# A change to a kernel

A Trainium2 kernel in raw Bass. Each change is traced through the code before it is run; then its result is given, and at the end why.

## The inputs

From the reference program:

~~~python
kernel_name = 'mk_conv_preact_d2_conv_nchw256_r2_3f93f1'
~~~

The reference program's inputs, by name, type and shape:

~~~text
x: float32 [2, 128, 32, 32]
L0_conv_Wq: float32 [8, 16, 16]
L0_conv_bq: float32 [8, 16]
L0_conv_Wk: float32 [8, 16, 16]
L0_conv_bk: float32 [8, 16]
L0_conv_Wv: float32 [8, 16, 16]
L0_conv_bv: float32 [8, 16]
L0_conv_Wp: float32 [8, 16, 16]
L0_conv_bp: float32 [8, 16]
L1_conv_conv_w: float32 [128, 1, 7, 7]
L1_conv_conv_b: float32 [128]
L1_conv_ln_g: float32 [128]
L1_conv_ln_b: float32 [128]
L1_conv_w1: float32 [128, 512]
L1_conv_b1: float32 [512]
L1_conv_w2: float32 [512, 128]
L1_conv_b2: float32 [128]
~~~

## The kernel

This version passes the check below. Parts that the changes do not touch are left out, as marked.

~~~python
from contextlib import ExitStack
import concourse.bass as bass
from concourse import mybir
F32 = mybir.dt.float32
BF16 = mybir.dt.bfloat16
ACT = mybir.ActivationFunctionType
ALU = mybir.AluOpType
AX = mybir.AxisListType
P = 128
B = 2
HEADS, D = 8, 16
SIDE = 32
N = SIDE * SIDE
T = B * HEADS
NT = N // P
HALF = N // 2
PARTS = 3
# ... lines 18 to 21 left out
SCALE = float(D) ** -0.5
VW = 32
PR = 4
KS = 7
PAD = KS // 2
WIDE = SIDE + 2 * PAD
PADDED = WIDE * WIDE
SHIFTS = 4
CG = P // SHIFTS
GROUPS = P // CG
SPAN = 2
# ... lines 33 to 41 stand in the diff
C_TAPS = C_MASK + CG
C_CONV = C_TAPS + TAPS
C_COLS = C_CONV + KS * KS
(V_BQ, V_BK, V_BP, V_CB, V_G, V_B, V_B2, V_B1) = range(C_COLS, C_COLS + 8)
C_END = V_B1 + FC
MIDDLE = T // 4 + 1
# ... lines 48 to 53 stand in the diff
        def sem(name):
            return ctx.enter_context(nc.semaphore(name))
        xs = sb("xs", [P, B, N])
        xn = sb("xn", [P, B, N])
        w = sb("w", [P, C_END])
        bv = sb("bv", [1, P])
# ... lines 60 to 62 left out
        ks = sb("ks", [P, T * N], BF16)
        va = sb("va", [P, T * NT * VW])
        pr = sb("pr", [P, PR, N])
# ... lines 66 to 73 left out
        ot = sb("ot", [P, NT, T * D])
        oc = sb("oc", [P, B, N])
        x1 = xs
        xpad = sb("xpad", [P, PADDED + SHIFTS])
        xr = sb("xr", [P, GROUPS, PADDED + SHIFTS])
# ... lines 79 to 86 stand in the diff
        warm = sb("warm", [P, HALF], BF16)
        b1s = sb("b1s", [P, FC])
        w1s = sb("w1s", [P, HID])
        w1g = sb("w1g", [P, HID])
        w2s = sb("w2s", [P, FC, P])
        ps = ctx.enter_context(nc.psum_tensor("ps", [P, 8, HALF], F32))
        sm = [ps[:, 2 * i:2 * i + 2, :].rearrange("p a n -> p (a n)") for i in range(2)]
        st = [ps[:, 4 + i, :] for i in range(2)]
        pv = ps[:, 6, :]
        mi = ps[:, 7, :]
# ... lines 97 to 99 left out
        acc = [spare[:, b * N:(b + 1) * N] for b in range(B)]
        acc_pool = spare[:, 2 * N:3 * N]
        product = spare[:, 3 * N:4 * N]
        y = [rest[:, b, :] for b in range(B)]
        whole = part[:, :, :, :].rearrange("p i n c -> p (i n c)").bitcast(F32)
        yc = [whole[:, b * N:(b + 1) * N] for b in range(B)]
# ... lines 106 to 117 stand in the diff
        ones = w[:, C_ONES:C_ONES + P]
        spreadm = ones
        def vec(c, n=1):
# ... lines 121 to 128 stand in the diff
            if full not in made:
                made[full] = sem(full)
            return made[full]
        s_ready = sem("s_ready")
        max_done = sem("max_done")
# ... lines 134 to 140 left out
        u_ready = sem("u_ready")
        ot_ready = sem("ot_ready")
        rd_ready = sem("rd_ready")
        ot_done = sem("ot_done")
        block = ctx.enter_context(nc.Block())
        def later(t, n):
# ... lines 147 to 154 stand in the diff
            nc.vector.bn_aggr(chan[:, :], stats[:, :]).then_inc(S("gn_chan"), 1)
            v.wait_ge(S("gn_mean"), n + 1)
            v.wait_ge(S("gn_chan"), n + 1)
            nc.vector.tensor_copy(mean[:, :], mi[:, 2 * n:2 * n + 1]).then_inc(S("gn_mean2"), 1)
            v.wait_ge(S("gn_mean2"), n + 1)
            nc.vector.tensor_tensor(dev[:, :], chan[:, 0:1], mean[:, :], ALU.subtract).then_inc(S("gn_dev"), 1)
            v.wait_ge(S("gn_dev"), n + 1)
            nc.vector.scalar_tensor_tensor(out=spread[:, :], in0=dev[:, :], scalar=dev[:, 0:1], in1=chan[:, 1:2],
                                           op0=ALU.mult, op1=ALU.add).then_inc(S("gn_spread"), 1)
# ... lines 164 to 173 stand in the diff
            nc.tensor.matmul(mi[:, 2 * n:2 * n + 1], group, chan[:, 0:1], start=True, stop=True).then_inc(S("gn_mean"), 1)
            t.wait_ge(S("gn_spread"), n + 1)
            nc.tensor.matmul(mi[:, 2 * n + 1:2 * n + 2], group, spread[:, :], start=True, stop=True)\
                .then_inc(S("gn_var"), 1)
        def gn_pool(g, n):
            ve, rs = gn_tiles[n][4:6]
            g.wait_ge(S("gn_ve"), n + 1)
            nc.gpsimd.tensor_tensor(rs[:, :], ve[:, :], power[:, 0:1], ALU.pow).then_inc(S("gn_rstd"), 1)
        @block.sync
        def _(sp):
# ... lines 184 to 189 left out
            def fetch_stack(b, lo, hi, done):
                for n in range(PARTS):
                    for i, (order, dst) in enumerate(((Q_ORDER, qs), (K_ORDER, ks))):
                        sp.wait_ge(S(f"sent{i}{n}", b), 16)
                        for g in range(STACK // D):
                            if order[g] == n:
                                sp.dma_start(
                                    dst[g * D:(g + 1) * D, (b * HEADS + lo) * N:(b * HEADS + hi) * N]
                                    .rearrange("d (h n) -> d h n", n=N),
                                    parts_dram[i, b, n, lo:hi].rearrange("h d n -> d h n")).then_inc(done, 16)
            sp.dma_start(xs[:, 0, :], x[0]).then_inc(S("x", 0), 16)
            sp.dma_start(w[:, :], wpack).then_inc(S("w"), 16)
            sp.dma_start(xs[:, 1, :], x[1]).then_inc(S("x", 1), 16)
            sp.dma_start(bv[:, :], bvrow).then_inc(S("bv"), 16)
            sp.dma_start(ks[STACK:ROWS, :], ones3).then_inc(S("kones"), 16)
            send_parts(0)
            fetch_stack(0, 0, 2, S("stack_first"))
            fetch_stack(0, 2, HEADS, S("stack", 0))
            sp.dma_start(w1s[:, :], w1).then_inc(S("w12"), 16)
            sp.dma_start(w2s[:, :, :], w2.rearrange("(f p) c -> p f c", p=P)).then_inc(S("w12"), 16)
            def row_max(s, r):
# ... lines 211 to 235 stand in the diff
            nc.gpsimd.memset(zeros[:, :], 0.0).then_inc(S("power"), 1)
            nc.gpsimd.memset(warm[:, :], 0.0).then_inc(S("warm"), 1)
# ... lines 238 to 240 left out
            g.wait_ge(S("power"), 2)
            g.wait_ge(S("w"), 16)
            nc.gpsimd.tensor_copy(idb[:, :], ident).then_inc(S("idb"), 1)
            for b in range(B):
                gn_pool(g, b)
            nc.gpsimd.memset(xpad[:, :], 0.0).then_inc(S("xpad0"), 1)
# ... lines 247 to 250 left out
            def split_max(s, r):
                if later(s, 2):
                    g.wait_ge(mt_ready, s - 1)
                g.wait_ge(max_done, NT * s + NT)
                hi, mid, lo = (mparts[:, r, n * NT:(n + 1) * NT] for n in range(PARTS))
                nc.gpsimd.tensor_tensor(hi, zeros[:, :], mx[:, r, :], ALU.subtract).then_inc(m_step, 1)
                g.wait_ge(m_step, 5 * s + 1)
                nc.gpsimd.tensor_tensor(mres[:, r, :], mx[:, r, :], hi, ALU.add).then_inc(m_step, 1)
                g.wait_ge(m_step, 5 * s + 2)
                nc.gpsimd.tensor_tensor(mid, zeros[:, :], mres[:, r, :], ALU.subtract).then_inc(m_step, 1)
                g.wait_ge(m_step, 5 * s + 3)
                nc.gpsimd.tensor_tensor(mlast[:, r, :], mres[:, r, :], mid, ALU.add).then_inc(m_step, 1)
                g.wait_ge(m_step, 5 * s + 4)
# ... lines 264 to 302 stand in the diff
            nc.scalar.activation(loaded[:, :], zeros[:, 0:1], ACT.Exp).then_inc(S("loaded"), 1)
            a.wait_ge(S("w"), 16)
            a.wait_ge(S("va0"), 2)
            for b in range(B):
                for i in range(2):
# ... lines 308 to 310 left out
                    nc.scalar.activation(part[:, i, 0, :], sm[i], ACT.Identity, bias=vec(V_BQ + i)).then_inc(S(f"part{i}0", b), 1)
                a.wait_ge(S("projv", b), 1)
                for c in range(2):
                    for j in range(4):
                        last = nc.scalar.activation(
# ... lines 316 to 318 left out
                last.then_inc(S("va", b), 1)
            def copy_max(s, r):
# ... lines 321 to 323 left out
                nc.scalar.activation(mrows[:, r, :], mt, ACT.Copy).then_inc(mt_done, 1)
            def copy_u(t, r):
                a.wait_ge(pv_done, NT * t + NT)
# ... lines 327 to 334 stand in the diff
                            a.wait_ge(pv_done, NT * t + (j - PR + 1))
                        nc.scalar.activation(pr[:, j % PR, c * HALF:(c + 1) * HALF], st[c], ACT.Exp,
                                             scale=SCALE).then_inc(exp_done, 1)
                    if j == 0 and later(t, 1):
                        copy_u(t - 1, 1 - r)
                    if j == 3 and not last:
                        copy_max(t + 1, 1 - r)
            def finish(b):
                a.wait_ge(S("ot_T", b), 1)
                nc.scalar.activation(oc[:, b, :], sm[0], ACT.Copy).then_inc(S("oc", b), 1)
            copy_max(0, 0)
            head(0, 0)
            head(1, 1)
            with a.Fori(1, MIDDLE) as pair:
                head(2 * pair, 0)
                head(2 * pair + 1, 1)
# ... lines 351 to 371 stand in the diff
                for i in range(2):
                    v.wait_ge(S(f"proj{i}", b), 1)
                    v.wait_ge(S(f"part{i}0", b), 1)
                    nc.vector.scalar_tensor_tensor(out=rest[:, i, :], in0=sm[i], scalar=vec(V_BQ + i),
                                                   in1=part[:, i, 0, :], op0=ALU.add, op1=ALU.subtract)\
                        .then_inc(S(f"rest{i}", b), 1)
            def split_parts(b):
# ... lines 379 to 383 left out
                for i in range(2):
                    v.wait_ge(S(f"part{i}1", b), 1)
                    if b:
                        v.wait_ge(S(f"sent{i}2", b - 1), 16)
# ... lines 388 to 397 stand in the diff
                if i == 0 and later(s, 2):
                    v.wait_ge(m_step, 5 * s - 5)
                nc.vector.tensor_reduce(mx[:, r, i:i + 1], sm[i % 2], AX.X, ALU.max).then_inc(max_done, 1)
            def normalise(t, r):
                v.wait_ge(ot_ready, t + 1)
                nc.vector.reciprocal(rden[:, r, :, :], otp[:, :, :, D]).then_inc(rd_ready, 1)
                v.wait_ge(rd_ready, t + 1)
                nc.vector.tensor_tensor(
                    ot[:, :, bass.ds(t * D, D)].rearrange("p (q k) d -> p q k d", k=2),
                    otp[:, :, :, 0:D],
                    rden[:, r, :, :].rearrange("p q (k a) -> p q k a", a=1).broadcast_to([P, 4, 2, D]), ALU.mult).then_inc(ot_done, 1)
            def head(t, r, ahead=True):
                for i in range(NT):
                    if ahead:
                        maxima(t + 2, r, i)
                    if i == 5 and later(t, 1):
                        normalise(t - 1, 1 - r)
            def finish(b):
                v.wait_ge(S("projp", b), 1)
                nc.vector.scalar_tensor_tensor(out=x1[:, b, :], in0=sm[1], scalar=vec(V_BP), in1=xs[:, b, :],
# ... lines 418 to 452 stand in the diff
                maxima(1, 1, i)
            split_parts(1)
            head(0, 0)
            head(1, 1)
            with v.Fori(1, MIDDLE) as pair:
                head(2 * pair, 0)
                head(2 * pair + 1, 1)
            finish(0)
            for t in range(2 * MIDDLE, 2 * MIDDLE + 2):
                head(t, t % 2)
# ... lines 463 to 511 stand in the diff
                t_.wait_ge(S("xn", b), 1)
# ... lines 513 to 517 left out
                for i in range(2):
                    for c in range(2):
                        last = nc.tensor.matmul(sm[i][:, c * HALF:(c + 1) * HALF], vec(C_WQ + i * P, P),
                                                xn[:, b, c * HALF:(c + 1) * HALF], start=True, stop=True)
                    last.then_inc(S(f"proj{i}", b), 1)
                t_.wait_ge(S("bv"), 16)
                for j in range(NT):
                    o = st[j // 4][:, (j % 4) * P:(j % 4 + 1) * P]
                    nc.tensor.matmul(o, xn[:, b, j * P:(j + 1) * P], vec(C_WV, P), start=True, stop=False)
                    last = nc.tensor.matmul(o, ones[0:1, :], bv[:, :], start=False, stop=True)
# ... lines 528 to 539 left out
            def scores(s, i):
                if not (isinstance(s, int) and NT * s + i < 2):
                    t_.wait_ge(max_done, NT * s + (i - 1))
                for c in range(2):
                    last = nc.tensor.matmul(sm[i % 2][:, c * HALF:(c + 1) * HALF],
# ... lines 545 to 554 left out
            def turn_u(t, r):
                t_.wait_ge(u_ready, t + 1)
                t_.wait_ge(mt_done, T if isinstance(t, int) and t >= T - 2 else t + 3)
                if later(t, 1):
                    t_.wait_ge(ot_done, t)
                for i in range(2):
                    last = nc.tensor.transpose(mi[:, OT_AT + i * P:OT_AT + (i + 1) * P],
                                               u[:, r, i * P:(i + 1) * P], ident)
                last.then_inc(ot_ready, 1)
# ... lines 564 to 570 left out
            def times_v(t, r, j):
                if j == 0:
                    if later(t, 1):
                        t_.wait_ge(u_ready, t)
                t_.wait_ge(exp_done, 2 * NT * t + (2 * j + 2))
                for q in range(4):
                    last = nc.tensor.matmul(pv[q * VW:(q + 1) * VW, 0:2 * P], va[:, (t * NT + j) * VW:(t * NT + j + 1) * VW],
# ... lines 578 to 584 stand in the diff
                    scores_t(t, j)
                    if j:
                        times_v(t, r, j - 1)
                    if j == 2 and not last:
                        turn_max(t + 1, 1 - r)
                    if j == 5 and later(t, 1):
# ... lines 591 to 596 stand in the diff
                t_.wait_ge(max_done, NT * T if b else NT * (2 * MIDDLE + 2))
                for i in range(NT):
                    last = nc.tensor.transpose(
                        sm[0][:, i * P:(i + 1) * P],
                        ot[:, i, b * P:(b + 1) * P], ident)
                last.then_inc(S("ot_T", b), 1)
                t_.wait_ge(S("oc", b), 1)
                for c in range(2):
                    last = nc.tensor.matmul(sm[1][:, c * HALF:(c + 1) * HALF], vec(C_WP, P),
                                            oc[:, b, c * HALF:(c + 1) * HALF], start=True, stop=True)
                last.then_inc(S("projp", b), 1)
# ... lines 608 to 626 left out
            finish(0)
            t_.wait_ge(S("x1", 0), 1)
            for t in range(2 * MIDDLE, 2 * MIDDLE + 2):
                head(t, t % 2)
            gn_pe(t_, B)
# ... lines 632 to 727 stand in the diff
    import concourse.bacc as bacc
# ... lines 729 to 738 left out
    centre = (eye - np.full((P, P), 1.0 / P, f32)).astype(f32)
# ... lines 740 to 769 left out
~~~

## The check

Each version is built for the chip and then run in the instruction-level simulator with its race detector on. The run must end, and the outputs must be finite and agree with the reference within bounds. A version can fail by a data race, a semaphore race, a deadlock, NaN or inf, wrong values, a read of memory that it has not written, or a refusal by the build. The simulator fills memory that was never written with NaN and refuses most reads of bytes that still belong to an earlier tile.

## Change 1, to the kernel above

~~~diff
--- before.py
+++ after.py
@@ -33,9 +33,11 @@
 TAPS = GROUPS * KS * SPAN
 HID = 4 * P
 FC = HID // P
-PE_ROWS = (4, 3)
-DVE_ROWS = (2, 3)
-POOL_ROWS = (1, 1)
+PE_ROWS = (4, 4)
+DVE_TAPS = (13, 14)
+POOL_TAPS = tuple(KS * KS - KS * PE_ROWS[b] - DVE_TAPS[b] for b in range(B))
+PIECES = ((0, 0, N), (1, 0, HALF), (1, HALF, N))
+TOP = SIDE // 2 + PAD
 GN_EPS = 1e-5
 LN_EPS = 1e-6
 (C_WQ, C_WK, C_WV, C_WP, C_ID, C_CENTRE, C_GROUP, C_MEAN, C_ONES, C_MASK) = range(0, 10 * P, P)
@@ -48,6 +50,7 @@
 OT_AT = 128
 def build(nc, x, wpack, bvrow, ones3, w1, w2, out):
     parts_dram = nc.dram_tensor("parts_dram", (2, B, PARTS, HEADS, D, N), BF16, kind="Internal").ap()
+    pad_dram = nc.dram_tensor("pad_dram", (B, P, PADDED + SHIFTS), F32, kind="Internal").ap()
     with ExitStack() as ctx:
         def sb(name, shape, dt=F32):
             return ctx.enter_context(nc.sbuf_tensor(name, shape, dt))
@@ -79,8 +82,8 @@
         wt = sb("wt", [P, TAPS, CG])
         gn_tiles = [[sb(f"gn{k}_{n}", [P, m]) for n, m in (("stats", 12), ("chan", 2), ("dev", 1), ("spread", 1), ("vareps", 1), ("rstd", 1), ("mean", 1))]
                     for k in range(2 * B)]
-        vareps = sb("vareps", [P, B, NT])
-        rstd = sb("rstd", [P, B, NT])
+        vareps = sb("vareps", [P, len(PIECES), NT])
+        rstd = sb("rstd", [P, len(PIECES), NT])
         zeros = sb("zeros", [P, NT])
         power = sb("power", [P, NT])
         loaded = sb("loaded", [P, 1])
@@ -106,12 +109,18 @@
         sq = y
         yn = xn
         diag = whole[:, B * N:(B + 1) * N]
-        hid = pr
+        hid = [ks[:, 0:HEADS * N].bitcast(F32).rearrange("p (f n) -> p f n", f=FC), pr]
         fin = [oc[:, b, :] for b in range(B)]
         lower = ps[:, 4:6, :].rearrange("p a n -> p (a n)")
-        conv_out = [sm[0], lower]
-        scale_out = [sm[0], lower]
+        conv_out = sm[0]
+        centred = sm[1]
         mlp_out = lower
+        def var_out(k):
+            return sm[0][:, 0:NT] if k == 0 else pv[:, NT * k:NT * k + tiles(k)]
+        def scale_out(k):
+            return sm[1] if k == 0 else mi
+        def tiles(k):
+            return (PIECES[k][2] - PIECES[k][1]) // P
         ident = w[:, C_ID:C_ID + P]
         centre = w[:, C_CENTRE:C_CENTRE + P]
         group = w[:, C_GROUP:C_GROUP + P]
@@ -121,8 +130,13 @@
             return w[:, c:c + n]
         def image(tile):
             return tile.rearrange("p (a c) -> p a c", c=SIDE)
-        def window(dy, dx):
-            return xpad[:, 0:PADDED].rearrange("p (a c) -> p a c", c=WIDE)[:, dy:dy + SIDE, dx:dx + SIDE]
+        def window(k, tap):
+            _, lo, hi = PIECES[k]
+            dy, dx = tap // KS, tap % KS
+            return xpad[:, 0:PADDED].rearrange("p (a c) -> p a c", c=WIDE)[
+                :, lo // SIDE + dy:hi // SIDE + dy, dx:dx + SIDE]
+        def weight(tap):
+            return w[:, C_CONV + tap:C_CONV + tap + 1]
         made = {}
         def S(name, b=None):
             full = name if b is None else f"{name}_{b}"
@@ -147,8 +161,8 @@
             return not isinstance(t, int) or t >= n
         def gn_dve(v, n, source, arrived, dest, done):
             stats, chan, dev, spread, ve, rs, mean = gn_tiles[n]
-            v.wait_ge(*arrived)
             for c in range(2):
+                v.wait_ge(*arrived(c))
                 nc.vector.bn_stats(stats[:, 6 * c:6 * c + 6],
                                    source[:, c * HALF:(c + 1) * HALF]).then_inc(S("gn_stats"), 1)
             v.wait_ge(S("gn_stats"), 2 * n + 2)
@@ -164,10 +178,14 @@
             v.wait_ge(S("gn_var"), n + 1)
             nc.vector.tensor_scalar(ve[:, :], mi[:, 2 * n + 1:2 * n + 2], GN_EPS, None, ALU.add).then_inc(S("gn_ve"), 1)
             v.wait_ge(S("gn_rstd"), n + 1)
-            if len(dest.shape) == 3:
-                source = source.rearrange("p (a c) -> p a c", c=SIDE)
-            nc.vector.tensor_scalar(dest, source, mean[:, 0:1], rs[:, 0:1],
-                                    ALU.subtract, ALU.mult).then_inc(done, 1)
+            if len(dest.shape) == 2:
+                nc.vector.tensor_scalar(dest, source, mean[:, 0:1], rs[:, 0:1],
+                                        ALU.subtract, ALU.mult).then_inc(done, 1)
+            else:
+                for c in range(2):
+                    rows = slice(c * SIDE // 2, (c + 1) * SIDE // 2)
+                    nc.vector.tensor_scalar(dest[:, rows, :], image(source)[:, rows, :], mean[:, 0:1], rs[:, 0:1],
+                                            ALU.subtract, ALU.mult).then_inc(done, 1)
         def gn_pe(t, n):
             _, chan, _, spread, _, _, _ = gn_tiles[n]
             t.wait_ge(S("gn_chan"), n + 1)
@@ -211,25 +229,38 @@
                 sp.wait_ge(mt_done, s + 1)
                 sp.dma_start(qs[STACK:ROWS, bass.ds(s * N, N)].rearrange("r (i p) -> r i p", p=P),
                              mrows[:, r, :]).then_inc(s_mrow[r], 16)
+            def replicate(b):
+                ends = (0, TOP * WIDE, (SIDE + PE_ROWS[b] - 1) * WIDE)
+                for h in range(2):
+                    lo, hi = ends[h], ends[h + 1]
+                    sp.wait_ge(S("xpad", b), h + 1)
+                    sp.dma_start(pad_dram[b, :, lo + h * (SHIFTS - 1):hi + SHIFTS - 1],
+                                 xpad[:, lo + h * (SHIFTS - 1):hi + SHIFTS - 1]).then_inc(S(f"pad_sent{h}", b), 16)
+                for h in range(2):
+                    lo, hi = ends[h], ends[h + 1]
+                    sp.wait_ge(S(f"pad_sent{h}", b), 16)
+                    if b:
+                        sp.wait_ge(S("conv0", b - 1), 1)
+                        sp.wait_ge(S("conv1", b - 1), 1)
+                    for s in range(SHIFTS):
+                        sp.dma_start(xr[s * CG:(s + 1) * CG, :, lo:hi],
+                                     pad_dram[b, :, lo + s:hi + s].rearrange("(g c) n -> c g n", c=CG))\
+                            .then_inc(S(f"rep{h}", b), 16)
             row_max(0, 0)
             row_max(1, 1)
             send_parts(1)
             fetch_stack(1, 0, HEADS, S("stack", 1))
-            with sp.Fori(1, T // 2) as pair:
+            with sp.Fori(1, T // 2 - 1) as pair:
                 row_max(2 * pair, 0)
                 row_max(2 * pair + 1, 1)
-            for b in range(B):
-                sp.wait_ge(S("xpad", b), 1)
-                if b:
-                    sp.wait_ge(S("conv", b - 1), 1)
-                for g in range(GROUPS):
-                    for s in range(SHIFTS):
-                        sp.dma_start(xr[s * CG:(s + 1) * CG, g, 0:PADDED],
-                                     xpad[g * CG:(g + 1) * CG, s:s + PADDED]).then_inc(S("rep", b), 16)
-            for b in range(B):
-                sp.wait_ge(S("fin", b), 1)
-                sp.dma_start(out[b], fin[b]).then_inc(S("out"), 16)
-            sp.wait_ge(S("out"), 16 * B)
+            replicate(0)
+            for s in range(T - 2, T):
+                row_max(s, s % 2)
+            replicate(1)
+            for k, (b, lo, hi) in enumerate(PIECES):
+                sp.wait_ge(S("fin", k), 1)
+                sp.dma_start(out[b][:, lo:hi], fin[b][:, lo:hi]).then_inc(S("out"), 16)
+            sp.wait_ge(S("out"), 16 * len(PIECES))
         @block.gpsimd
         def _(g):
             nc.gpsimd.memset(power[:, :], -0.5).then_inc(S("power"), 1)
@@ -264,39 +295,47 @@
                 nc.gpsimd.tensor_tensor(lo, zeros[:, :], mlast[:, r, :], ALU.subtract).then_inc(m_step, 1)
             split_max(0, 0)
             split_max(1, 1)
-            made_taps = []
-            def conv_taps(b, n):
-                first = KS - POOL_ROWS[b]
-                for k in range(len(made_taps), min(len(made_taps) + n, POOL_ROWS[b] * KS)):
-                    dy, dx = first + k // KS, k % KS
-                    weight = w[:, C_CONV + dy * KS + dx:C_CONV + dy * KS + dx + 1]
+            def conv_taps(lo, hi):
+                for k in range(lo, min(hi, POOL_TAPS[0])):
+                    tap = KS * PE_ROWS[0] + DVE_TAPS[0] + k
                     if k == 0:
-                        g.wait_ge(S("xpad", b), 1)
-                        if b:
-                            g.wait_ge(S("acc", b - 1), 1)
-                        nc.gpsimd.tensor_scalar(image(acc_pool), window(dy, dx), weight, 0.0, ALU.mult, ALU.add)\
-                            .then_inc(S("pool_tap", b), 1)
+                        g.wait_ge(S("xpad", 0), 2)
+                        nc.gpsimd.tensor_scalar(image(acc_pool), window(0, tap), weight(tap), 0.0, ALU.mult, ALU.add)\
+                            .then_inc(S("pool_tap", 0), 1)
                     else:
-                        g.wait_ge(S("pool_tap", b), k)
-                        nc.gpsimd.tensor_scalar(image(product), window(dy, dx), weight, 0.0, ALU.mult, ALU.add)\
-                            .then_inc(S("pool_product", b), 1)
-                        g.wait_ge(S("pool_product", b), k)
-                        nc.gpsimd.tensor_tensor(acc_pool, acc_pool, product, ALU.add).then_inc(S("pool_tap", b), 1)
-                    made_taps.append(k)
+                        g.wait_ge(S("pool_tap", 0), k)
+                        nc.gpsimd.tensor_scalar(image(product), window(0, tap), weight(tap), 0.0, ALU.mult, ALU.add)\
+                            .then_inc(S("pool_product"), 1)
+                        g.wait_ge(S("pool_product"), k)
+                        nc.gpsimd.tensor_tensor(acc_pool, acc_pool, product, ALU.add).then_inc(S("pool_tap", 0), 1)
+            def add_products(h, lo, hi):
+                for k in range(max(lo, 1), min(hi, POOL_TAPS[1])):
+                    m = (POOL_TAPS[1] - 1) * h + k - 1
+                    g.wait_ge(S("act_product"), POOL_TAPS[1] * h + k + 1)
+                    if m:
+                        g.wait_ge(S("pool_tap", 1), m)
+                    half = acc_pool[:, h * HALF:(h + 1) * HALF]
+                    nc.gpsimd.tensor_tensor(half, half, product[:, m % 2 * HALF:(m % 2 + 1) * HALF], ALU.add)\
+                        .then_inc(S("pool_tap", 1), 1)
+            def ln_pow(k):
+                g.wait_ge(S("ln_ve", k), 1)
+                nc.gpsimd.tensor_tensor(rstd[:, k, 0:tiles(k)], vareps[:, k, 0:tiles(k)], power[:, 0:tiles(k)],
+                                        ALU.pow).then_inc(S("ln_rstd", k), 1)
             with g.Fori(1, MIDDLE + 2) as pair:
                 split_max(2 * pair, 0)
                 split_max(2 * pair + 1, 1)
             gn_pool(g, B)
             for s in (T - 2, T - 1):
                 split_max(s, s % 2)
-                conv_taps(0, 2)
-            conv_taps(0, KS * KS)
+                conv_taps(2 * (s - T + 2), 2 * (s - T + 3))
+            conv_taps(4, POOL_TAPS[0])
+            ln_pow(0)
             gn_pool(g, B + 1)
-            made_taps.clear()
-            conv_taps(1, KS * KS)
-            for b in range(B):
-                g.wait_ge(S("ln_ve", b), 1)
-                nc.gpsimd.tensor_tensor(rstd[:, b, :], vareps[:, b, :], power[:, :], ALU.pow).then_inc(S("ln_rstd", b), 1)
+            add_products(0, 0, POOL_TAPS[1])
+            add_products(1, 0, 4)
+            ln_pow(1)
+            add_products(1, 4, POOL_TAPS[1])
+            ln_pow(2)
         @block.scalar
         def _(a):
             a.wait_ge(S("power"), 2)
@@ -327,8 +366,10 @@
                 if later(t, 2):
                     a.wait_ge(ot_ready, t - 1)
                 nc.scalar.activation(u[:, r, :], pv[:, 0:2 * P], ACT.Copy).then_inc(u_ready, 1)
-            def head(t, r, last=False):
+            def head(t, r, last=False, middle=None):
                 for j in range(NT):
+                    if j == 4 and middle:
+                        middle()
                     for c in range(2):
                         a.wait_ge(st_ready, 2 * NT * t + (2 * j + c + 1))
                         if c == 0 and not (isinstance(t, int) and NT * t + j < PR):
@@ -351,21 +392,45 @@
             finish(0)
             for t in range(2 * MIDDLE, T - 2):
                 head(t, t % 2)
+            def ln_square(k):
+                b, lo, hi = PIECES[k]
+                a.wait_ge(S("centred", k), 1)
+                nc.scalar.activation(sq[b][:, lo:hi], centred[:, lo:hi], ACT.Square).then_inc(S("sq", k), 1)
+                nc.scalar.activation(yc[b][:, lo:hi], centred[:, lo:hi], ACT.Copy).then_inc(S("yc", k), 1)
+            def gelus(k):
+                b, lo, hi = PIECES[k]
+                for f in range(FC):
+                    a.wait_ge(S("hid"), FC * k + f + 1)
+                    a.wait_ge(S("b1"), 1)
+                    nc.scalar.activation(hid[b][:, f, lo:hi], sm[f % 2][:, lo:hi], ACT.Gelu,
+                                         bias=b1s[:, f:f + 1]).then_inc(S("gelu"), 1)
+            def products(h, lo, hi):
+                for k in range(lo, min(hi, POOL_TAPS[1])):
+                    tap = KS * PE_ROWS[1] + DVE_TAPS[1] + k
+                    a.wait_ge(S("xpad", 1), 2)
+                    a.wait_ge(S("acc", 0), 1)
+                    if k == 0:
+                        dest = acc_pool[:, h * HALF:(h + 1) * HALF]
+                    else:
+                        m = (POOL_TAPS[1] - 1) * h + k - 1
+                        if m >= 2:
+                            a.wait_ge(S("pool_tap", 1), m - 1)
+                        dest = product[:, m % 2 * HALF:(m % 2 + 1) * HALF]
+                    nc.scalar.activation(image(dest), window(1 + h, tap), ACT.Copy, scale=weight(tap))\
+                        .then_inc(S("act_product"), 1)
             head(T - 2, 0)
-            head(T - 1, 1, last=True)
+            head(T - 1, 1, last=True, middle=lambda: ln_square(0))
             copy_u(T - 1, 1)
-            finish(1)
-            for b in range(B):
-                a.wait_ge(S("centred", b), 1)
-                nc.scalar.activation(sq[b], sm[1], ACT.Square).then_inc(S("sq", b), 1)
-                nc.scalar.activation(yc[b], sm[1], ACT.Copy).then_inc(S("yc", b), 1)
-            for b in range(B):
-                for f in range(FC):
-                    a.wait_ge(S("hid"), FC * b + f + 1)
-                    if b:
-                        a.wait_ge(S("mlp", 0), 1)
-                    a.wait_ge(S("b1"), 1)
-                    nc.scalar.activation(hid[:, f, :], sm[f % 2], ACT.Gelu, bias=b1s[:, f:f + 1]).then_inc(S("gelu"), 1)
+            a.wait_ge(S("ot_T", 1), 1)
+            nc.scalar.activation(oc[:, 1, 0:HALF], lower[:, 0:HALF], ACT.Copy).then_inc(S("oc", 1), 1)
+            gelus(0)
+            products(0, 0, POOL_TAPS[1])
+            products(1, 0, 4)
+            ln_square(1)
+            products(1, 4, POOL_TAPS[1])
+            gelus(1)
+            ln_square(2)
+            gelus(2)
         @block.vector
         def _(v):
             def split_rest(b):
@@ -388,10 +453,10 @@
                     nc.vector.tensor_tensor(part[:, i, 2, :], rest[:, i, :], part[:, i, 1, :], ALU.subtract)\
                         .then_inc(S(f"part{i}2", b), 1)
             v.wait_ge(S("w"), 16)
-            gn_dve(v, 0, xs[:, 0, :], (S("x", 0), 16), xn[:, 0, :], S("xn", 0))
+            gn_dve(v, 0, xs[:, 0, :], lambda c: (S("x", 0), 16), xn[:, 0, :], S("xn", 0))
             split_rest(0)
             split_parts(0)
-            gn_dve(v, 1, xs[:, 1, :], (S("x", 1), 16), xn[:, 1, :], S("xn", 1))
+            gn_dve(v, 1, xs[:, 1, :], lambda c: (S("x", 1), 16), xn[:, 1, :], S("xn", 1))
             split_rest(1)
             def maxima(s, r, i):
                 v.wait_ge(s_ready, NT * s + (i + 1))
@@ -418,35 +483,63 @@
                                                op0=ALU.add, op1=ALU.add).then_inc(S("x1", b), 1)
             def norm_mid(b):
                 if b:
-                    v.wait_ge(S("rep", b - 1), 16 * GROUPS * SHIFTS)
-                    v.wait_ge(S("pool_tap", b - 1), POOL_ROWS[b - 1] * KS)
+                    for h in range(2):
+                        v.wait_ge(S(f"pad_sent{h}", b - 1), 16)
+                    v.wait_ge(S("pool_tap", b - 1), POOL_TAPS[b - 1])
                 v.wait_ge(S("xpad0"), 1)
                 inner = xpad[:, 0:PADDED].rearrange("p (a c) -> p a c", c=WIDE)[:, PAD:PAD + SIDE, PAD:PAD + SIDE]
-                gn_dve(v, B + b, x1[:, b, :], (S("x1", b), 1), inner, S("xpad", b))
-            made_taps = []
-            def conv_taps(b, n):
-                for k in range(len(made_taps), min(len(made_taps) + n, DVE_ROWS[b] * KS)):
-                    dy, dx = PE_ROWS[b] + k // KS, k % KS
-                    weight = w[:, C_CONV + dy * KS + dx:C_CONV + dy * KS + dx + 1]
-                    if k == 0:
-                        v.wait_ge(S("xpad", b), 1)
+                gn_dve(v, B + b, x1[:, b, :], lambda c: (S("x1", b), c + 1 if b else 1), inner, S("xpad", b))
+            def conv_taps(k, lo, hi=None):
+                b, first, end = PIECES[k]
+                before = DVE_TAPS[b] * (k - b)
+                sums = image(acc[b][:, first:end])
+                for n in range(lo, DVE_TAPS[b] if hi is None else min(hi, DVE_TAPS[b])):
+                    tap = KS * PE_ROWS[b] + n
+                    if n == 0:
+                        v.wait_ge(S("xpad", b), 2)
                         if b == 0:
                             v.wait_ge(st_ready, 2 * NT * (HEADS + 1))
-                        nc.vector.tensor_scalar(image(acc[b]), window(dy, dx), weight, vec(V_CB), ALU.mult, ALU.add)\
+                        nc.vector.tensor_scalar(sums, window(k, tap), weight(tap), vec(V_CB), ALU.mult, ALU.add)\
                             .then_inc(S("dve_tap", b), 1)
                     else:
-                        v.wait_ge(S("dve_tap", b), k)
-                        nc.vector.scalar_tensor_tensor(out=image(acc[b]), in0=window(dy, dx), scalar=weight,
-                                                       in1=image(acc[b]), op0=ALU.mult, op1=ALU.add)\
-                            .then_inc(S("dve_tap", b), 1)
-                    made_taps.append(k)
-            def conv_sum(b):
-                v.wait_ge(S("dve_tap", b), DVE_ROWS[b] * KS)
-                v.wait_ge(S("pool_tap", b), POOL_ROWS[b] * KS)
-                nc.vector.tensor_tensor(acc[b], acc[b], acc_pool, ALU.add).then_inc(S("acc", b), 1)
-                v.wait_ge(S("acc", b), 1)
-                v.wait_ge(S("conv", b), 1)
-                nc.vector.tensor_tensor(y[b], conv_out[b], acc[b], ALU.add).then_inc(S("y", b), 1)
+                        v.wait_ge(S("dve_tap", b), before + n)
+                        nc.vector.scalar_tensor_tensor(out=sums, in0=window(k, tap), scalar=weight(tap), in1=sums,
+                                                       op0=ALU.mult, op1=ALU.add).then_inc(S("dve_tap", b), 1)
+            def conv_sum(k):
+                b, lo, hi = PIECES[k]
+                v.wait_ge(S("dve_tap", b), DVE_TAPS[b] * (k - b + 1))
+                v.wait_ge(S("pool_tap", b), (POOL_TAPS[b] - b) * (k - b + 1))
+                nc.vector.tensor_tensor(acc[b][:, lo:hi], acc[b][:, lo:hi], acc_pool[:, lo:hi], ALU.add)\
+                    .then_inc(S("acc", k), 1)
+                v.wait_ge(S("acc", k), 1)
+                v.wait_ge(S(f"conv{lo // HALF}", b), 1)
+                v.wait_ge(S(f"conv{hi // HALF - 1}", b), 1)
+                nc.vector.tensor_tensor(y[b][:, lo:hi], conv_out[:, lo:hi], acc[b][:, lo:hi], ALU.add)\
+                    .then_inc(S("y", k), 1)
+            def ln_root(k):
+                v.wait_ge(S("ln_var", k), 1)
+                nc.vector.tensor_scalar(vareps[:, k, 0:tiles(k)], var_out(k), LN_EPS, None, ALU.add)\
+                    .then_inc(S("ln_ve", k), 1)
+            def ln_diag(k):
+                v.wait_ge(S("ln_rstd", k), 1)
+                if k:
+                    v.wait_ge(S("scale", k - 1), 1)
+                nc.vector.tensor_tensor(
+                    diag[:, 0:tiles(k) * P].rearrange("p (i c) -> p i c", c=P),
+                    ident.rearrange("p (a c) -> p a c", a=1).broadcast_to([P, tiles(k), P]),
+                    rstd[:, k, 0:tiles(k)].rearrange("p (i a) -> p i a", a=1).broadcast_to([P, tiles(k), P]), ALU.mult)\
+                    .then_inc(S("diag", k), 1)
+            def ln_apply(k):
+                b, lo, hi = PIECES[k]
+                v.wait_ge(S("scale", k), 1)
+                v.wait_ge(S("yc", k), 1)
+                nc.vector.tensor_tensor(yn[:, b, lo:hi], yc[b][:, lo:hi], scale_out(k)[:, 0:hi - lo], ALU.mult)\
+                    .then_inc(S("yn", k), 1)
+            def output(k):
+                b, lo, hi = PIECES[k]
+                v.wait_ge(S("mlp", k), 1)
+                nc.vector.scalar_tensor_tensor(out=fin[b][:, lo:hi], in0=mlp_out[:, lo:hi], scalar=vec(V_B2),
+                                               in1=x1[:, b, lo:hi], op0=ALU.add, op1=ALU.add).then_inc(S("fin", k), 1)
             for i in range(NT):
                 maxima(0, 0, i)
             for i in range(NT):
@@ -463,49 +556,44 @@
             norm_mid(0)
             for t in range(2 * MIDDLE + 2, T - 2):
                 head(t, t % 2)
-            conv_taps(0, KS)
-            head(T - 2, 0, ahead=False)
-            conv_taps(0, KS)
-            head(T - 1, 1, ahead=False)
-            conv_taps(0, KS * KS)
-            normalise(T - 1, 1)
             v.wait_ge(S("w12"), 32)
             nc.vector.tensor_scalar(w1g[:, :], w1s[:, :], vec(V_G), None, ALU.mult).then_inc(S("w1g"), 1)
+            conv_taps(0, 0, 3)
             v.wait_ge(S("lnb"), 1)
-            nc.vector.tensor_tensor(b1s[:, :], pv[:, 0:FC], vec(V_B1, FC), ALU.add).then_inc(S("b1"), 1)
-            def ln_root(b):
-                v.wait_ge(S("ln_var", b), 1)
-                nc.vector.tensor_scalar(vareps[:, b, :], pv[:, 32 + NT * b:32 + NT * b + NT], LN_EPS, None, ALU.add)\
-                    .then_inc(S("ln_ve", b), 1)
-                v.wait_ge(S("ln_ve", b), 1)
-                v.wait_ge(S("ln_rstd", b), 1)
-                if b:
-                    v.wait_ge(S("scale", b - 1), 1)
-                nc.vector.tensor_tensor(
-                    diag.rearrange("p (i c) -> p i c", c=P),
-                    ident.rearrange("p (a c) -> p a c", a=1).broadcast_to([P, NT, P]),
-                    rstd[:, b, :].rearrange("p (i a) -> p i a", a=1).broadcast_to([P, NT, P]), ALU.mult)\
-                    .then_inc(S("diag", b), 1)
-            def ln_apply(b):
-                v.wait_ge(S("scale", b), 1)
-                v.wait_ge(S("yc", b), 1)
-                nc.vector.tensor_tensor(yn[:, b, :], yc[b], scale_out[b], ALU.mult).then_inc(S("yn", b), 1)
-            made_taps.clear()
-            finish(1)
+            nc.vector.tensor_tensor(b1s[:, :], sm[1][:, 0:FC], vec(V_B1, FC), ALU.add).then_inc(S("b1"), 1)
+            conv_taps(0, 3, 8)
+            normalise(T - 3, 1)
+            conv_taps(0, 8)
+            conv_sum(0)
+            ln_root(0)
+            ln_diag(0)
+            normalise(T - 2, 0)
+            ln_apply(0)
+            normalise(T - 1, 1)
+            v.wait_ge(S("ot_T", 1), 2)
+            nc.vector.tensor_copy(oc[:, 1, HALF:N], lower[:, HALF:N]).then_inc(S("oc_low"), 1)
+            for c in range(2):
+                v.wait_ge(S("projp", 1), c + 1)
+                cols = slice(c * HALF, (c + 1) * HALF)
+                nc.vector.scalar_tensor_tensor(out=x1[:, 1, cols], in0=lower[:, cols], scalar=vec(V_BP),
+                                               in1=xs[:, 1, cols], op0=ALU.add, op1=ALU.add).then_inc(S("x1", 1), 1)
             norm_mid(1)
-            conv_sum(0)
-            conv_taps(1, 7)
-            ln_root(0)
-            conv_taps(1, 4)
-            ln_apply(0)
-            conv_taps(1, KS * KS)
+            conv_taps(1, 0)
+            output(0)
             conv_sum(1)
+            conv_taps(2, 0, 5)
             ln_root(1)
+            conv_taps(2, 5, 6)
+            ln_diag(1)
+            conv_taps(2, 6, 8)
             ln_apply(1)
-            for b in range(B):
-                v.wait_ge(S("mlp", b), 1)
-                nc.vector.scalar_tensor_tensor(out=fin[b], in0=mlp_out, scalar=vec(V_B2), in1=x1[:, b, :],
-                                               op0=ALU.add, op1=ALU.add).then_inc(S("fin", b), 1)
+            conv_taps(2, 8)
+            conv_sum(2)
+            ln_root(2)
+            ln_diag(2)
+            ln_apply(2)
+            output(1)
+            output(2)
         @block.tensor
         def _(t_):
             def project(b):
@@ -578,7 +666,7 @@
                                             pr[:, j % PR, 2 * P * q:2 * P * (q + 1)],
                                             start=(j == 0), stop=(j == NT - 1))
                 last.then_inc(pv_done, 1)
-            def head(t, r, ahead=True, last=False):
+            def head(t, r, ahead=True, last=False, also=()):
                 for j in range(NT):
                     if j == 0:
                         t_.wait_ge(s_mrow[r], (t - r) * 8 + 16)
@@ -591,6 +679,9 @@
                         turn_u(t - 1, 1 - r)
                     if ahead:
                         scores(t + 2, j)
+                    for step, function, *given in also:
+                        if step == j:
+                            function(*given)
                 times_v(t, r, NT - 1)
             def finish(b):
                 t_.wait_ge(ot_done, HEADS * (b + 1))
@@ -632,96 +723,128 @@
             t_.wait_ge(S("gn_ve"), B + 1)
             for t in range(2 * MIDDLE + 2, T - 2):
                 head(t, t % 2)
-            head(T - 2, 0, ahead=False)
-            head(T - 1, 1, ahead=False, last=True)
-            turn_u(T - 1, 1)
-            def conv(b, half):
-                for m in range(PE_ROWS[b] * SPAN):
+            def conv(b, half, lo, hi):
+                if lo == 0:
+                    t_.wait_ge(S(f"rep{half}", b), 16 * SHIFTS)
+                for m in range(lo, hi):
                     dy, e = m // SPAN, m % SPAN
                     at = (dy + half * SIDE // 2) * WIDE + e * SHIFTS
                     for g in range(GROUPS):
                         rows = xr[:, g, at:at + SIDE // 2 * WIDE].rearrange("p (a c) -> p a c", c=WIDE)
-                        last = nc.tensor.matmul(conv_out[b][g * CG:(g + 1) * CG, half * HALF:(half + 1) * HALF],
+                        last = nc.tensor.matmul(conv_out[g * CG:(g + 1) * CG, half * HALF:(half + 1) * HALF],
                                                 wt[:, g * KS * SPAN + m, :], rows[:, :, 0:SIDE],
                                                 start=(m == 0), stop=(m == PE_ROWS[b] * SPAN - 1))
-                if half:
-                    last.then_inc(S("conv", b), 1)
-            def centre_out(b):
-                t_.wait_ge(S("y", b), 1)
-                if b:
-                    t_.wait_ge(S("yc", b - 1), 1)
-                for c in range(2):
-                    last = nc.tensor.matmul(sm[1][:, c * HALF:(c + 1) * HALF], centre, y[b][:, c * HALF:(c + 1) * HALF],
-                                            start=True, stop=True)
-                last.then_inc(S("centred", b), 1)
-            def ln_var(b):
-                t_.wait_ge(S("sq", b), 1)
-                t_.wait_ge(S("ln_ve", b - 1) if b else S("b1"), 1)
-                for i in range(NT):
-                    last = nc.tensor.matmul(pv[:, 32 + NT * b + i:32 + NT * b + i + 1], sq[b][:, i * P:(i + 1) * P],
+                if hi == PE_ROWS[b] * SPAN:
+                    last.then_inc(S(f"conv{half}", b), 1)
+            def first_bias():
+                t_.wait_ge(S("w12"), 32)
+                t_.wait_ge(S("wt"), 1)
+                t_.wait_ge(max_done, NT * T)
+                for f in range(FC):
+                    last = nc.tensor.matmul(sm[1][:, f:f + 1], w1s[:, f * P:(f + 1) * P], vec(V_B), start=True, stop=True)
+                last.then_inc(S("lnb"), 1)
+            def banks(k):
+                _, lo, hi = PIECES[k]
+                return [slice(c, c + HALF) for c in range(lo, hi, HALF)]
+            def centre_out(k):
+                b = PIECES[k][0]
+                t_.wait_ge(S("y", k), 1)
+                t_.wait_ge(S("b1"), 1)
+                for cols in banks(k):
+                    last = nc.tensor.matmul(centred[:, cols], centre, y[b][:, cols], start=True, stop=True)
+                last.then_inc(S("centred", k), 1)
+            def ln_var(k):
+                b, lo, _ = PIECES[k]
+                t_.wait_ge(S("sq", k), 1)
+                if k == 2:
+                    t_.wait_ge(S("ln_ve", 1), 1)
+                for i in range(tiles(k)):
+                    last = nc.tensor.matmul(var_out(k)[:, i:i + 1], sq[b][:, lo + i * P:lo + (i + 1) * P],
                                             vec(C_MEAN), start=True, stop=True)
-                last.then_inc(S("ln_var", b), 1)
-            def ln_scale(b):
-                t_.wait_ge(S("diag", b), 1)
-                for c in range(2):
-                    last = nc.tensor.matmul(scale_out[b][:, c * HALF:(c + 1) * HALF], spreadm,
+                last.then_inc(S("ln_var", k), 1)
+            def ln_scale(k):
+                t_.wait_ge(S("diag", k), 1)
+                t_.wait_ge(S("yn", 1) if k == 2 else S("yc", k), 1)
+                for c in range(len(banks(k))):
+                    last = nc.tensor.matmul(scale_out(k)[:, c * HALF:(c + 1) * HALF], ones,
                                             diag[:, c * HALF:(c + 1) * HALF], start=True, stop=True)
-                last.then_inc(S("scale", b), 1)
-            def mlp(b, f):
+                last.then_inc(S("scale", k), 1)
+            def mlp(k, f, c=None):
+                b = PIECES[k][0]
                 if f == 0:
-                    t_.wait_ge(S("yn", b), 1)
+                    t_.wait_ge(S("yn", k), 1)
                     t_.wait_ge(S("w1g"), 1)
-                if b or f >= 2:
-                    t_.wait_ge(S("gelu"), FC * b + f - 1)
-                elif f == 1:
-                    t_.wait_ge(S("yc", 1), 1)
-                for c in range(2):
-                    last = nc.tensor.matmul(sm[f % 2][:, c * HALF:(c + 1) * HALF], w1g[:, f * P:(f + 1) * P],
-                                            yn[:, b, c * HALF:(c + 1) * HALF], start=True, stop=True)
-                last.then_inc(S("hid"), 1)
-            def mlp_down(b, f):
-                t_.wait_ge(S("gelu"), FC * b + f + 1)
+                elif f >= 2:
+                    t_.wait_ge(S("gelu"), FC * k + f - 1)
+                for n, cols in enumerate(banks(k)):
+                    if c is None or c == n:
+                        last = nc.tensor.matmul(sm[f % 2][:, cols], w1g[:, f * P:(f + 1) * P],
+                                                yn[:, b, cols], start=True, stop=True)
+                if c != 0:
+                    last.then_inc(S("hid"), 1)
+            def mlp_down(k, f):
+                b = PIECES[k][0]
+                t_.wait_ge(S("gelu"), FC * k + f + 1)
                 if f == 0:
-                    t_.wait_ge(S("fin", 0) if b else S("yn", 1), 1)
-                for c in range(2):
-                    last = nc.tensor.matmul(mlp_out[:, c * HALF:(c + 1) * HALF], w2s[:, f, :],
-                                            hid[:, f, c * HALF:(c + 1) * HALF], start=(f == 0), stop=(f == FC - 1),
-                                            skip_group_check=True)
+                    if k:
+                        t_.wait_ge(S("fin", 0), 1)
+                    else:
+                        t_.wait_ge(S("x1", 1), 2)
+                for cols in banks(k):
+                    last = nc.tensor.matmul(mlp_out[:, cols], w2s[:, f, :], hid[b][:, f, cols],
+                                            start=(f == 0), stop=(f == FC - 1), skip_group_check=True)
                 if f == FC - 1:
-                    last.then_inc(S("mlp", b), 1)
-            t_.wait_ge(S("w12"), 32)
-            t_.wait_ge(u_ready, T)
-            for f in range(FC):
-                last = nc.tensor.matmul(pv[:, f:f + 1], w1s[:, f * P:(f + 1) * P], vec(V_B), start=True, stop=True)
-            last.then_inc(S("lnb"), 1)
-            finish(1)
-            t_.wait_ge(S("wt"), 1)
-            t_.wait_ge(S("rep", 0), 16 * GROUPS * SHIFTS)
-            conv(0, 0)
+                    last.then_inc(S("mlp", k), 1)
+            units = PE_ROWS[0] * SPAN
+            head(T - 2, 0, ahead=False,
+                 also=[(0, first_bias)] + [(n * 7 // units + 1, conv, 0, 0, n, n + 1) for n in range(units)])
+            head(T - 1, 1, ahead=False, last=True,
+                 also=[(n * 2 // units, conv, 0, 1, n, n + 1) for n in range(units)]
+                 + [(3, centre_out, 0), (5, ln_var, 0), (7, ln_scale, 0)])
+            mlp(0, 0, 0)
+            turn_u(T - 1, 1)
+            mlp(0, 0, 1)
+            t_.wait_ge(ot_done, T)
+            for i in range(NT):
+                last = nc.tensor.transpose(lower[:, i * P:(i + 1) * P], ot[:, i, P:2 * P], ident)
+                if i % (NT // 2) == NT // 2 - 1:
+                    last.then_inc(S("ot_T", 1), 1)
+            mlp(0, 1, 0)
+            for c, done in enumerate((S("oc", 1), S("oc_low"))):
+                t_.wait_ge(done, 1)
+                nc.tensor.matmul(lower[:, c * HALF:(c + 1) * HALF], vec(C_WP, P), oc[:, 1, c * HALF:(c + 1) * HALF],
+                                 start=True, stop=True).then_inc(S("projp", 1), 1)
+            mlp(0, 1, 1)
+            mlp(0, 2)
             gn_pe(t_, B + 1)
-            conv(0, 1)
-            centre_out(0)
-            ln_var(0)
-            t_.wait_ge(S("rep", 1), 16 * GROUPS * SHIFTS)
-            conv(1, 0)
-            ln_scale(0)
-            conv(1, 1)
-            centre_out(1)
-            mlp(0, 0)
-            ln_var(1)
-            mlp(0, 1)
-            mlp(0, 2)
-            ln_scale(1)
             mlp(0, 3)
             for f in range(FC):
                 mlp_down(0, f)
+            units = PE_ROWS[1] * SPAN
+            conv(1, 0, 0, units)
+            conv(1, 1, 0, units // 2)
+            centre_out(1)
+            conv(1, 1, units // 2, units - 1)
+            ln_var(1)
+            conv(1, 1, units - 1, units)
+            ln_scale(1)
             mlp(1, 0)
             mlp(1, 1)
+            centre_out(2)
+            mlp(1, 2)
+            ln_var(2)
+            mlp(1, 3)
+            mlp_down(1, 0)
+            ln_scale(2)
+            for f in range(1, FC):
+                mlp_down(1, f)
+            mlp(2, 0)
+            mlp(2, 1)
             for f in range(2, FC):
-                mlp(1, f)
-                mlp_down(1, f - 2)
+                mlp(2, f)
+                mlp_down(2, f - 2)
             for f in range(2, FC):
-                mlp_down(1, f)
+                mlp_down(2, f)
     return nc
 def kernel(**inputs):
     import numpy as np
~~~

### Trace

1. Hunks in order:
   - Constants: `PE_ROWS` becomes (4, 4). `DVE_TAPS` is (13, 14), `POOL_TAPS` is 49-28-13 = 8 and 49-28-14 = 7. `PIECES` has three entries and `TOP` is 19.
   - A DRAM buffer `pad_dram` is added; `vareps` and `rstd` grow to three pieces.
   - Views: `hid` is split into a view of `ks` and `pr`. `conv_out` is sm[0] (banks 0, 1), `centred` is sm[1] (2, 3), `var_out` is in sm[0] or pv (6), `scale_out` is sm[1] or mi (7).
   - `gn_dve`: per-half arrival, and two increments for a 3-D `dest`.
   - Sync: `replicate` goes through DRAM; the row-max loop is cut to pair 6 and the output is stored by piece.
   - Pool: taps for image 0, `add_products` for image 1, `ln_pow`.
   - Scalar: `ln_square`, `gelus`, `products`, and a new tail order.
   - Vector: taps, sums and layer norm by piece, in a new order.
   - Tensor: `also` steps inside the last two heads, and a new tail.

2. Does `replicate` read bytes not yet written? `ends` is (0, 722, 1330). The first send covers columns 0 to 724 after `xpad` reaches 1, which means padded rows 3 to 18 are done. Columns 722 to 724 are left padding of row 19, zero from the memset. The second covers 725 to 1332 after `xpad` reaches 2. The gather reads up to 1330+3 = 1333, exclusive, after both `pad_sent` waits. The extents agree.

3. Does the convolution stay inside what was gathered? For half 0 the last element is 3*38+4+15*38+31 = 719, below 722. For half 1 it is 19*38+4+15*38+31 = 1327, below 1330. Half 1 starts at 608, in the first region, and half 0 has already waited for `rep0` at 64 on the same queue. The overwrite for image 1 waits for `conv0` and `conv1` of image 0.

4. Can sync stall head 14? `row_max(14)` now follows `replicate(0)`, which needs `xpad` of image 0 at 2. Vector writes it in `norm_mid(0)` before its heads 12 and 13, and tensor serves `gn_pe(t_, B)` before its own head 12. No path leads back to `row_max(14)`.

5. Image 0 in heads 14 and 15: `first_bias` writes sm[1] after `t_.wait_ge(max_done, NT * T)`, which also frees sm[0] from the maxima. Convolution half 0 takes steps 1 to 7 of head 14; half 1 takes steps 0 and 1 of head 15. `centre_out(0)` is at step 3, after `y` 0. On scalar the `middle` callback runs before j = 4. By then the exponentials for j = 3 have been made, so tensor can finish step 4 and its `times_v(3)`. At step 5 `ln_var(0)` gets `sq` 0, and at step 7 `ln_scale(0)` gets `diag` 0, for which pool needs only its 8 taps. This part moves forward.

6. The second attention output: the transposes into `lower` come after `ot_done` at 16, and `turn_u(15)` has waited for `u_ready` at 16, so the exponentials no longer read banks 4 and 5. `ot_T` 1 rises once per bank; scalar reads bank 4 after 1 and vector reads bank 5 after 2. `projp` also rises once per bank. No two engines meet in a bank here.

7. `hid` counts for piece 0: `if c != 0:` means the c = 0 calls add nothing. `mlp(0,0,1)`, `mlp(0,1,1)`, `mlp(0,2)` and `mlp(0,3)` bring it to 4. `gelus(0)` waits for 1 to 4, and tensor waits for `gelu` at 1 and 2 before f = 2 and 3. `gn_pe(t_, B + 1)` lies between those two but needs only vector. Piece 0 completes.

8. Is the two-slot `product` ring safe? For h = 0, k = 1 and 2 fill slots 0 and 1. At k = 3, m = 2 and scalar waits for `pool_tap` at 1, the add of m = 0. For h = 1, k = 1, m = 6 waits for 5, the add of m = 4. The last, m = 11, waits for 10. Pool's `act_product` wait is 7h+k+1. The totals, 6 and 12, match the waits in `conv_sum`. The ring holds.

9. Piece 1: `centre_out(1)` needs `y` 1, which needs `conv0` of image 1, 14 vector taps and 6 pool adds. Scalar makes `products(1, 0, 4)` and then `ln_square(1)`. Tensor then passes `ln_var(1)`, the last half-1 unit, `ln_scale(1)`, `mlp(1, 0)` and `mlp(1, 1)`, bringing `hid` to 6.

10. Is the order for pieces 1 and 2 consistent between scalar and tensor? Scalar's tail is `products(1, 4, POOL_TAPS[1])`, `gelus(1)`, `ln_square(2)`, `gelus(2)`. Tensor's is `mlp(1, 1)`, `centre_out(2)`, `mlp(1, 2)`, `ln_var(2)`, `mlp(1, 3)`.
    - `mlp(1, 2)` waits for `gelu` at 4+2-1 = 5, satisfied by piece 1's f = 0, and raises `hid` to 7.
    - `ln_var(2)` begins with `t_.wait_ge(S("sq", k), 1)` for k = 2.
    - The only increment of `sq` 2 is the Square in `ln_square(2)`, behind `gelus(1)` on scalar's stream.
    - `gelus(1)` at f = 3 executes `a.wait_ge(S("hid"), FC * k + f + 1)`, which is 4+3+1 = 8.
    - The eighth increment is `mlp(1, 3)`, behind `ln_var(2)` on tensor.

11. Could anything else break that circle? `hid` is incremented only in `mlp`, and every `mlp` call after `mlp(1, 2)` stands after `ln_var(2)`. The Trainium skill states that each engine has its own instruction stream. Its TensorE page says that only LDWEIGHTS are pulled ahead and that MATMULs stay in program order, so `mlp(1, 3)` cannot pass the blocked wait. Scalar's queue is strict FIFO, so `ln_square(2)` cannot pass `gelus(1)`. `hid` stays at 7 and `sq` 2 at 0.

12. Do the other engines merely follow? Vector can finish `conv_sum(2)` and then waits in `ln_root(2)` for `ln_var` 2. Pool waits in `ln_pow(2)` for `ln_ve` 2. Sync waits for `fin` 1, since vector's `output(1)` comes later still. None supplies the missing increments.

13. Remaining places: `hid[0]` covers `ks[:, 0:HEADS * N]`, 8192 bf16 or 4096 fp32, the FC * N needed. `gelus(0)` writes it after the last head, when batch 0's keys are no longer read. The definition of `spare` is left out, so its overlap with that view cannot be shown. The added SBUF is 64 bytes per partition.

14. Weighing: the circle between `hid` at 8 and `sq` 2 at 1 does not depend on timing; it closes on every schedule. No unordered access or illegal operand was established before that point. The forecast is a hang in the tail of image 1: tensor stopped in `ln_var(2)` and scalar in the last step of `gelus(1)`.

Verdict before the run: it deadlocks (chance of passing: 2 in 100).

### Result

The version deadlocked.

~~~text
DeadlockException: Deadlock detected!
simulate(): machine quiescent with 7 timeline(s) still parked — deadlock:
  Core 0: ACT waits for PE, PE waits for ACT.
  The program has branches, so an instruction said to be still to come may never run.
  Core 0: ACT is stuck at I-1112 (EventSemaphore, just before kernel.py:405): hid (Sem197) is 7 and must be >= 8. PE I-3706 (Matmult, kernel.py:781) would add 1, but comes 5 instructions after I-3700, where PE is stuck; 4 more instructions would add to it.
  Core 0: PE is stuck at I-3700 (EventSemaphore, just before kernel.py:762): sq_2 (Sem205) is 0 and must be >= 1. ACT I-1115 (Activation, kernel.py:398) would add 1, but comes 2 instructions after I-1112, where ACT is stuck.
  Core 0: SP is stuck at I-213 (DMACopy, kernel.py:262): fin_1 (Sem161) is 0 and must be >= 1. DVE I-1662 (TensorScalarPtr, kernel.py:541) would add 1, but comes 5 instructions after I-1654, where DVE is stuck.
  Core 0: PL is stuck at I-413 (TensorTensor, kernel.py:322): ln_ve_2 (Sem179) is 0 and must be >= 1. DVE I-1654 (TensorScalarPtr, kernel.py:521) would add 1, but DVE is stuck at it.
  Core 0: DVE is stuck at I-1654 (TensorScalarPtr, kernel.py:521): ln_var_2 (Sem245) is 0 and must be >= 1. PE I-3704 (Matmult, kernel.py:762) would add 1, but comes 4 instructions after I-3700, where PE is stuck.
~~~

## Trying a fix

Step 10 of the trace found it. ACT waits in `gelus(1)` for `hid` at 8, which only `mlp(1, 3)` gives; PE waits for `sq_2` in `ln_var(2)`, placed before that call. Calling `ln_var(2)` after `mlp(1, 3)` breaks the circle and leaves ACT's order alone.

~~~diff
--- before.py
+++ after.py
@@ -833,6 +833,6 @@
             centre_out(2)
             mlp(1, 2)
+            mlp(1, 3)
             ln_var(2)
-            mlp(1, 3)
             mlp_down(1, 0)
             ln_scale(2)
~~~

`mlp(1, 3)` needs `gelu` at 6, which piece 1's f = 1 gives. It raises `hid` to 8, so `ln_square(2)` can run and `ln_var(2)` gets `sq` 2. `centred` 2 lies in bank 3, while `mlp(1, 3)` writes bank 2 and the variances go to bank 6. No count or allocation changes. The remaining tail had not run, so a hidden race there, or an overlap of `hid[0]` with the left-out `spare`, is the main risk. Chance of passing: 84 in 100.

The patched version passed the check.

The pass confirms that the circle is gone and that the rest of the tail, from `ln_var(2)` on, which the first run never passed, runs clean; the patched version was not run on a chip. The patch cures the fault. It gives up nothing that could have run: with ACT's order as it is, the Square that `ln_var(2)` reads comes after all of `gelus(1)`, and so after `mlp(1, 3)`. The forecast's risk about `spare` rested on a left-out line.

## Why change 1 failed

The rule that decides is that two in-order streams may not each hold the increment that the other awaits behind their own wait. It comes from the code's order and from the Trainium skill: ScalarE's queue is strict FIFO, and MATMULs stay in program order. Before the change, ACT made the Squares of both images ahead of every Gelu, so `ln_var(1)` could stand between `mlp(0, 0)` and `mlp(0, 1)`. A chip would hang too (not run).

The trace in hindsight. Steps 10 and 11 decided it, and they hold. Recounted, `gelu` at 5, `hid` at 6 after step 9, and the `product` ring's totals of 6 and 12 all hold. Step 12's three downstream waits match the message. The first run settles that heads 14 and 15 and the Gelus of piece 0 complete. Step 5's progress through step 4 rested on left-out lines of `scores_t`; step 13's doubt about `spare` also rests on a left-out line, and the patched version's clean check in the simulator answers it.

To carry over. When two in-order engines interleave work from several pieces, write both streams side by side and check for each wait that its increment does not stand behind a wait on the other engine that needs a later increment from this one.
